# A change to a kernel

A Trainium2 kernel in Tile for eight cores. Each change is traced through the code before it is run; then its result is given, and at the end why.

## The inputs

From the reference program:

~~~python
kernel_name = 'mk_decoder_postln_d1_seqx_r8_4dee4f'
~~~

The reference program's inputs, by name, type and shape, before any split over the cores:

~~~text
x: bfloat16 [16, 56, 128]
ctx_768: bfloat16 [16, 1500, 96]
L0_attn_in_proj_w: bfloat16 [128, 288]
L0_attn_conv_w: bfloat16 [4, 1, 288]
L0_attn_conv_b: bfloat16 [288]
L0_attn_theta: bfloat16 [1, 1, 32, 4, 4]
L0_attn_decay_slopes: bfloat16 [28]
L0_attn_anchor_slopes: bfloat16 [4]
L0_attn_score_scale: bfloat16 [32]
L0_attn_deriv_logits: bfloat16 [3]
L0_attn_norm_scale: bfloat16 [32]
L0_attn_W_re: bfloat16 [16, 4]
L0_attn_W_im: bfloat16 [16, 4]
L0_attn_out_proj_w: bfloat16 [128, 128]
L0_xattn_Wq: bfloat16 [128, 128]
L0_xattn_bq: bfloat16 [128]
L0_xattn_Wk: bfloat16 [96, 128]
L0_xattn_bk: bfloat16 [128]
L0_xattn_Wv: bfloat16 [96, 128]
L0_xattn_bv: bfloat16 [128]
L0_ffn_Wr: bfloat16 [8, 128]
L0_ffn_br: bfloat16 [8]
L0_ffn_W1: bfloat16 [8, 512, 128]
L0_ffn_b1: bfloat16 [8, 512]
L0_ffn_W2: bfloat16 [8, 128, 512]
L0_ffn_b2: bfloat16 [8, 128]
L0_ffn_gamma: bfloat16 [128]
L0_ffn_beta: bfloat16 [128]
~~~

## The kernel

This version passes the check below.

~~~python
import math
import concourse.bass as bass
import concourse.tile as tile
from concourse import mybir
ACT = mybir.ActivationFunctionType
OP = mybir.AluOpType
AX = mybir.AxisListType
F32 = mybir.dt.float32
F16 = mybir.dt.float16
BF = mybir.dt.bfloat16
E = mybir.EngineType
U32 = mybir.dt.uint32
I32 = mybir.dt.int32
SHARD = ("core_a", "core_b", "hbm")
MAGIC = 12582912.0
TWO_PI = 6.283185
T = 128
C = 112
def input_shard_spec():
    return {
        "x": (SHARD, None, None),
        "ctx_768": (SHARD, None, None),
        "L0_ffn_W1": (SHARD, None, None),
        "L0_ffn_b1": (SHARD, None),
        "L0_ffn_W2": (SHARD, None, None),
    }
def bcast(ap, parts):
    return ap.unsqueeze(0).broadcast_to([parts] + list(ap.shape))
def kernel(tc: tile.TileContext, ins: dict, outs: list) -> None:
    nc = tc.nc
    V, S, G, PE, SY = nc.vector, nc.scalar, nc.gpsimd, nc.tensor, nc.sync
    ins = {k: v[tuple(slice(None) for _ in v.shape)] for k, v in ins.items()}
    A = {k[8:]: v for k, v in ins.items() if k.startswith("L0_attn_")}
    X = {k[9:]: v for k, v in ins.items() if k.startswith("L0_xattn_")}
    Fn = {k[7:]: v for k, v in ins.items() if k.startswith("L0_ffn_")}
    x_in, ctx_in, out = ins["x"], ins["ctx_768"], outs[0][:, :, :]
    groups = [list(range(8))]
    with (
        tc.tile_pool(name="sb", bufs=1) as sb,
        tc.tile_pool(name="ps", bufs=1, space=bass.MemoryType.PSUM) as ps,
        tc.manual_schedule(engines={E.PE, E.Activation, E.DVE, E.SP}),
    ):
        def st(shape, dt, name):
            return sb.tile(shape, dt, name=name)
        psum = ps.tile([128, 8, 512], F32, name="psum")
        def pt(bank, shape, dt=F32):
            v = psum[0:shape[0], bank]
            v = v.bitcast(BF) if dt == BF else v
            v = v[:, 0:math.prod(shape[1:])]
            if len(shape) == 3:
                v = v.rearrange("p (a b) -> p a b", a=shape[1])
            if len(shape) == 4:
                v = v.rearrange("p (a b c) -> p a b c", a=shape[1], b=shape[2])
            return v
        x_bf = st([56, 2, 128], BF, "x_bf")
        SY.dma_start(out=x_bf[:], in_=x_in.rearrange("b l d -> l b d"))
        cw = st([4, 288], BF, "cw")
        S.dma_start(out=cw[:], in_=A["conv_w"].rearrange("j o c -> j (o c)"))
        S.preload_act_table_set("natural_log_exp_and_others")
        w_in = st([128, 288], BF, "w_in")
        SY.dma_start(out=w_in[:], in_=A["in_proj_w"])
        sl = st([T, 32], BF, "sl")
        SY.dma_start(out=sl[:, 0:28], in_=bcast(A["decay_slopes"], T))
        SY.dma_start(out=sl[:, 28:32], in_=bcast(A["anchor_slopes"], T))
        ssc = st([T, 32], BF, "ssc")
        SY.dma_start(out=ssc[:], in_=bcast(A["score_scale"], T))
        dl = st([T, 3], BF, "dl")
        SY.dma_start(out=dl[:], in_=bcast(A["deriv_logits"], T))
        th = st([T, 512], BF, "th")
        SY.dma_start(out=th[:], in_=bcast(A["theta"].flatten(), T))
        wq = st([128, 128], BF, "wq")
        SY.dma_start(out=wq[:], in_=X["Wq"])
        wk = st([96, 128], BF, "wk")
        SY.dma_start(out=wk[:], in_=X["Wk"])
        wo = st([128, 128], BF, "wo")
        SY.dma_start(out=wo[:], in_=A["out_proj_w"])
        w1 = st([128, 4, 128], BF, "w1")
        SY.dma_start(out=w1[:], in_=Fn["W1"].rearrange("e (p c) d -> p (e c) d", c=4))
        b1 = st([128, 4], BF, "b1")
        SY.dma_start(out=b1[:], in_=Fn["b1"].rearrange("e (p c) -> p (e c)", c=4))
        ctr = st([125, 2, 12, 96], BF, "ctr")
        SY.dma_start(out=ctr[:].rearrange("p b c d -> p b (c d)"), in_=ctx_in.rearrange("b (p c) d -> p b (c d)", c=12))
        w2 = st([128, 512], BF, "w2")
        SY.dma_start(out=w2[:], in_=Fn["W2"].rearrange("e d f -> d (e f)"))
        bq = st([128, 1], BF, "bq")
        SY.dma_start(out=bq[:], in_=X["bq"].unsqueeze(1))
        wv = st([96, 128], BF, "wv")
        SY.dma_start(out=wv[:], in_=X["Wv"])
        bvb = st([T, 128], BF, "bvb")
        SY.dma_start(out=bvb[:], in_=bcast(X["bv"], T))
        wr = st([8, 128], BF, "wr")
        SY.dma_start(out=wr[:], in_=Fn["Wr"])
        br = st([T, 8], BF, "br")
        SY.dma_start(out=br[:], in_=bcast(Fn["br"], T))
        b2 = st([8, 128], BF, "b2")
        SY.dma_start(out=b2[:], in_=Fn["b2"])
        gam = st([T, 128], BF, "gam")
        SY.dma_start(out=gam[:], in_=bcast(Fn["gamma"], T))
        bet = st([T, 128], BF, "bet")
        SY.dma_start(out=bet[:], in_=bcast(Fn["beta"], T))
        pool_order = tc.manual_schedule(engines={E.Pool})
        pool_order.__enter__()
        wz = st([128, 128], BF, "wz")
        V.memset(wz[:], 0.0)
        p_warm = pt(7, [128, 128])
        def warm(n):
            for _ in range(n):
                PE.matmul(p_warm[:], wz[:], wz[:], start=True, stop=True)
        idb = st([128, 128], BF, "idb")
        V.memset(idb[:], 1.0)
        G.affine_select(out=idb[:], in_=idb[:], pattern=[[1, 128]], compare_op=OP.is_equal,
                        fill=0.0, base=0, channel_multiplier=-1)
        par = st([T, 1], I32, "par")
        G.iota(par[:], pattern=[[0, 1]], base=0, channel_multiplier=1)
        cb = st([1, 288], BF, "cb")
        G.dma_start(out=cb[:], in_=A["conv_b"].unsqueeze(0))
        wri = st([4, 2, 16], BF, "wri")
        for r, k in enumerate(("W_re", "W_im")):
            G.dma_start(out=wri[:, r], in_=A[k].rearrange("(h m) o -> h (m o)", h=4))
        nsb = st([4, 2, 4], BF, "nsb")
        G.dma_start(out=nsb[:], in_=A["norm_scale"].rearrange("(r h m) -> h r m", r=2, h=4))
        xT = st([128, 128], BF, "xT")
        V.memset(xT[:], 0.0)
        zx, zg, zs = st([128, 131], BF, "zx"), st([128, 131], BF, "zg"), st([32, 131], BF, "zs")
        for z in (zx, zg, zs):
            V.memset(z[:, 0:3], 0.0)
        yg = st([128, T], BF, "yg")
        V.memset(yg[:], 0.0)
        ones = st([1, 128], BF, "ones")
        V.memset(ones[:], 1.0)
        epst = st([128, 1], F32, "epst")
        V.memset(epst[:], 1e-5)
        hpi = st([T, 1], F32, "hpi")
        V.memset(hpi[:], math.pi / 2)
        lnb = st([128, 1], F32, "lnb")
        V.memset(lnb[:], -10.0 * math.log(2.0))
        r2c = st([T, 128], BF, "r2c")
        tri = st([T, T], BF, "tri")
        V.memset(tri[:], 1.0)
        blk = st([128, 32, 4], BF, "blk")
        V.memset(blk[:], 1.0)
        pos0 = st([T, 1], I32, "pos0")
        V.tensor_scalar(pos0[:], par[:], 63, None, OP.bitwise_and)
        npos = st([T, 32], F32, "npos")
        V.tensor_scalar(npos[:, 0:28], pos0[:].broadcast_to([T, 28]), 55.0, -55.0, OP.min, OP.add)
        V.tensor_scalar(npos[:, 28:32], pos0[:].broadcast_to([T, 4]), 55.0, -1.0, OP.min, OP.mult)
        sel = st([4, 32, 4], BF, "sel")
        V.tensor_scalar(sel[:], idb[0:4, 0:4].unsqueeze(1).broadcast_to([4, 32, 4]), -1.0, None, OP.mult)
        cen = st([128, 128], BF, "cen")
        V.tensor_scalar(cen[:], idb[:], -1.0 / 128, None, OP.add)
        idf = st([128, 128], F32, "idf")
        V.tensor_copy(idf[:], idb[:])
        G.affine_select(out=tri[:], in_=tri[:], pattern=[[1, T]], compare_op=OP.is_ge,
                        fill=0.0, base=0, channel_multiplier=-1)
        G.memset(tri[0:64, 64:128], 0.0)
        cwT = st([128, 3, 4], F32, "cwT")
        dg = st([128, 4, 128], BF, "dg")
        wns4 = st([4, 8, 4], BF, "wns4")
        def pool_dg():
            G.tensor_tensor(dg[:], idb[:].unsqueeze(1).broadcast_to([128, 4, 128]), cwT[:, 1].unsqueeze(2).broadcast_to([128, 4, 128]), OP.mult)
        def pool_wns4():
            G.tensor_tensor(wns4[:], wri[:].rearrange("p r (m o) -> p (r m) o", o=4),
                            nsb[:].rearrange("p r m -> p (r m)").unsqueeze(2).broadcast_to([4, 8, 4]), OP.mult)
        def pool_blk():
            G.affine_select(out=blk[:], in_=blk[:], pattern=[[-4, 32], [0, 4]], compare_op=OP.is_ge,
                            fill=0.0, base=0, channel_multiplier=1)
            G.affine_select(out=blk[:], in_=blk[:], pattern=[[4, 32], [0, 4]], compare_op=OP.is_ge,
                            fill=0.0, base=3, channel_multiplier=-1)
        p_wn = pt(4, [128, 32], F32)
        wns = st([128, 8, 4], BF, "wns")
        bd = st([128, 8, 32, 4], BF, "bd")
        wn_mm = lambda: PE.matmul(p_wn[:], sel[:].rearrange("p k h -> p (k h)"), wns4[:].rearrange("p r o -> p (r o)"), start=True, stop=True)
        wn_cp = lambda: V.tensor_copy(wns[:].rearrange("p r o -> p (r o)"), p_wn[:])
        def pool_bd(r):
            G.tensor_tensor(bd[:, 4 * r:4 * r + 4], blk[:].unsqueeze(1).broadcast_to([128, 4, 32, 4]),
                            wns[:, 4 * r:4 * r + 4].unsqueeze(2).broadcast_to([128, 4, 32, 4]), OP.mult)
        w1m = st([128, 4, 128], BF, "w1m")
        def make_w1m():
            G.tensor_tensor(w1m[:, :, 0:127], w1[:, :, 0:127], w1[:, :, 127:128].broadcast_to([128, 4, 127]), OP.subtract)
            G.tensor_copy(w1m[:, :, 127], b1[:])
        bqx = st([128, 128], BF, "bqx")
        iot = st([T, 8], F32, "iot")
        warm(6)
        p_xT = pt(0, [128, 2, 64], BF)
        for b in range(2):
            PE.transpose(p_xT[:, b, 0:56], x_bf[:, b], idb[0:56, 0:56])
        p_cw = pt(3, [128, 3, 4], BF)
        for n in (2, 0, 1):
            c = min(128, 288 - 128 * n)
            PE.transpose(p_cw[0:c, n], cw[:, 128 * n:128 * n + c], idb[0:4, 0:4])
        V.tensor_copy(xT[:].rearrange("d (b l) -> d b l", b=2)[:, :, 0:56], p_xT[:, :, 0:56])
        V.tensor_copy(cwT[0:32, 2], p_cw[0:32, 2])
        V.tensor_copy(cwT[:, 0:2], p_cw[:, 0:2])
        ds = st([32, 4, 32], BF, "ds")
        V.tensor_tensor(ds[:], idb[0:32, 0:32].unsqueeze(1).broadcast_to([32, 4, 32]), cwT[0:32, 2].unsqueeze(2).broadcast_to([32, 4, 32]), OP.mult)
        dx = st([128, 4, 128], BF, "dx")
        for j in range(4):
            V.tensor_scalar(dx[:, j], idb[:], cwT[:, 0, j:j + 1], None, OP.mult)
        pool_dg()
        xTv = xT[:]
        p_zs, p_zx, p_zg = pt(4, [32, T]), pt(0, [128, T]), pt(6, [128, T])
        PE.matmul(p_zs[:], w_in[:, 256:288], xTv, start=True, stop=True)
        PE.matmul(p_zx[:], w_in[:, 0:128], xTv, start=True, stop=True)
        PE.matmul(p_zg[:], w_in[:, 128:256], xTv, start=True, stop=True)
        S.copy(zs[:, 3:131], p_zs[:])
        S.copy(zx[:, 3:131], p_zx[:])
        na = st([T, 32], F32, "na")
        S.activation(na[:], sl[:], ACT.Abs)
        sp = st([T, 32], F32, "sp")
        V.scalar_tensor_tensor(sp[:], sl[:], 0.0, npos[:], OP.max, OP.mult)
        p_sr = pt(5, [T, 32], F32)
        p_x = pt(1, [T, 128], F32)
        p_g = pt(2, [128, 2, 56])
        for j in range(4):
            PE.matmul(p_sr[:], zs[:, j:j + T], ds[:, j], start=j == 0, stop=False)
        PE.matmul(p_sr[:], ones[:], cb[:, 256:288], start=False, stop=True)
        PE.matmul(p_x[:], ones[:], cb[:, 0:128], start=True, stop=False)
        for j in range(4):
            PE.matmul(p_x[:], zx[:, j:j + T], dx[:, j], start=False, stop=j == 3)
        warm(8)
        spe = st([T, 32], F32, "spe")
        S.activation(spe[:], na[:], ACT.Exp, scale=-1.0)
        spl = st([T, 32], F32, "spl")
        S.activation(spl[:], spe[:], ACT.Ln, bias=1.0)
        S.copy(zg[:, 3:131], p_zg[:])
        s1 = st([T, 32], F32, "s1")
        V.tensor_tensor(s1[:], p_sr[:], ssc[:], OP.mult)
        s2 = st([T, 32], F32, "s2")
        V.tensor_scalar(s2[:], s1[:], 20.0, -20.0, OP.min, OP.max)
        dmx = st([T, 1], F32, "dmx")
        V.tensor_reduce(dmx[:], dl[:], AX.X, OP.max, negate=True)
        dec = st([T, 32], F32, "dec")
        V.tensor_tensor(dec[:], spl[:], npos[:], OP.mult)
        s3 = st([T, 32], F32, "s3")
        V.tensor_tensor(s3[:], s2[:], sp[:], OP.add)
        arg = st([T, 32], F32, "arg")
        V.tensor_tensor(arg[:], dec[:], s3[:], OP.add)
        de = st([T, 3], F32, "de")
        dsum = st([T, 1], F32, "dsum")
        S.activation(de[:], dl[:], ACT.Exp, bias=dmx[:], accum_out=dsum[:])
        pwx = st([T, 32, 4], BF, "pwx")
        S.activation(pwx[:], arg[:].unsqueeze(2).broadcast_to([T, 32, 4]), ACT.Exp)
        S.preload_act_table_set("silu_and_others")
        ph = st([T, 4, 128], F32, "ph")
        rr = st([T, 4, 128], F32, "rr")
        uu = st([T, 4, 128], F16, "uu")
        ua = st([T, 4, 128], F16, "ua")
        sc = st([T, 2, 2, 2, 128], BF, "sc")
        rem = st([T, 2, 4, 128], BF, "rem")
        thv = th[:].rearrange("t (k m) -> t m k", m=4)
        hsl = [slice(0, 2), slice(2, 4)]
        i16 = mybir.dt.int16
        xv = st([T, 128], F32, "xv")
        V.tensor_copy(xv[:], p_x[:])
        for hs in hsl:
            V.scalar_tensor_tensor(ph[:, hs], xv[:].unsqueeze(1).broadcast_to([T, 2, 128]), 1.0 / (2 * math.pi), thv[:, hs], OP.mult, OP.mult)
        for hs in hsl:
            V.tensor_scalar(rr[:, hs], ph[:, hs], MAGIC, MAGIC, OP.add, OP.subtract)
        pl = st([T, 3, 128], F32, "pl")
        pp = st([T, 128], BF, "pp")
        G.tensor_scalar(pl[:, 0], xv[:], de[:, 2:3], de[:, 1:2], OP.mult, OP.subtract)
        G.tensor_tensor(pl[:, 1], pl[:, 0], xv[:], OP.mult)
        pool_wns4()
        G.tensor_scalar(pl[:, 2], pl[:, 1], de[:, 0:1], None, OP.subtract)
        G.tensor_tensor(pp[:], pl[:, 2], pwx[:].rearrange("t k h -> t (k h)"), OP.mult)
        pool_blk()
        for hs in hsl:
            V.tensor_tensor(uu[:, hs], ph[:, hs], rr[:, hs], OP.subtract)
            V.tensor_scalar(ua[:, hs].bitcast(i16), uu[:, hs].bitcast(i16), 0x7FFF, None, OP.bitwise_and)
        for h, hs in enumerate(hsl):
            S.activation(sc[:, h, 1], uu[:, hs], ACT.Sin, scale=TWO_PI)
            S.activation(sc[:, h, 0], ua[:, hs], ACT.Sin, scale=-TWO_PI, bias=hpi[:])
        scl = 1.0 / math.sqrt(128.0)
        tri3 = tri[:].rearrange("p (b l) -> p b l", b=2)[:, :, 0:56]
        p_den = pt(3, [128, 2, 56])
        PE.matmul(p_den, pwx[:].rearrange("t k h -> t (k h)"), tri3, start=True, stop=True)
        p_den = pt(3, [128, C])
        warm(3)
        for j in range(4):
            PE.matmul(p_g, dg[:, j], zg[:, j:j + T].rearrange("p (b l) -> p b l", b=2)[:, :, 0:56], start=j == 0, stop=False)
        PE.matmul(p_g, cb[:, 128:256], ones[:].rearrange("p (b l) -> p b l", b=2)[:, :, 0:56], start=False, stop=True)
        p_g = pt(2, [128, C])
        ctxT = st([96, 2, 12, 125], BF, "ctxT")
        def ctx_tr(i):
            p = pt((5, 6, 4)[i], [96, 2, 4, 128], BF)
            for b in range(2):
                for c in range(4):
                    PE.transpose(p[:, b, c, 0:125], ctr[:, b, 4 * i + c], idb[0:125, 0:125])
            return p
        p_w3 = pt(6, [128, 3, 128], F32)
        PE.matmul(p_w3[:, 0], wq[:], cen[:], start=True, stop=True)
        PE.matmul(p_w3[:, 1], wo[:], idb[:], start=True, stop=True)
        PE.matmul(p_w3[:, 2, 0:96], wk[:], idb[0:96, 0:96], start=True, stop=True)
        wn_mm()
        warm(13)
        wn_cp()
        pool_bd(0)
        pool_bd(1)
        G.tensor_copy(bqx[:], bq[:].broadcast_to([128, 128]))
        make_w1m()
        wrc = st([8, 128], F32, "wrc")
        wrm = st([8, 2], F32, "wrm")
        wrT = st([128, 8], F32, "wrT")
        G.iota(iot[:], pattern=[[1, 8]], base=0, channel_multiplier=0, allow_small_or_imprecise_dtypes=True)
        gt = st([128, C], F32, "gt")
        S.activation(gt[:], p_g[:], ACT.Silu)
        S.preload_act_table_set("natural_log_exp_and_others")
        dn = st([128, C], F32, "dn")
        V.tensor_scalar(dn[:], p_den[:], 1e-4, dsum[:], OP.max, OP.mult)
        dn3 = st([128, C], F32, "dn3")
        V.scalar_tensor_tensor(dn3[:], dn[:], 32e-5, dn[:], OP.mult, OP.mult)
        for h in range(2):
            V.tensor_tensor(rem[:, h], sc[:, h].rearrange("t r m k -> t (r m) k"), pp[:].unsqueeze(1).broadcast_to([T, 4, 128]), OP.mult)
        num = st([128, 2, 4, C], BF, "num")
        sq = st([128, 2, 4, C], BF, "sq")
        p_n = []
        for h in range(2):
            p = pt(h, [128, 4, C])
            for m in range(4):
                PE.matmul(p[:, m].rearrange("p (b l) -> p b l", b=2), rem[:, h, m], tri3, start=True, stop=True)
            p_n.append(p)
        V.tensor_copy(num[:, 0], p_n[0][:])
        S.activation(sq[:, 1], p_n[1][:], ACT.Square)
        V.tensor_tensor(sq[:, 0], num[:, 0], num[:, 0], OP.mult)
        V.tensor_copy(num[:, 1], p_n[1][:])
        w3 = st([128, 3, 128], BF, "w3")
        wqT, woT, wkT = w3[:, 0], w3[:, 1], w3[:, 2, 0:96]
        S.copy(w3[:].rearrange("p a b -> p (a b)")[:, 0:352], p_w3[:].rearrange("p a b -> p (a b)")[:, 0:352])
        wrj = st([8, 128], F32, "wrj")
        S.activation(wrj[:], wr[:], ACT.Copy, accum_out=wrm[:, 0:1])
        G.tensor_scalar(wrm[:, 1:2], wrm[:, 0:1], -1.0 / 128, None, OP.mult)
        G.tensor_scalar(wrc[:], wr[:], wrm[:, 1:2], None, OP.add)
        pool_order.__exit__(None, None, None)
        p_t0 = ctx_tr(0)
        p_y = pt(2, [128, C])
        p_ms = pt(3, [128, C])
        blkf = blk[:].rearrange("p k o -> p (k o)")
        def y_mm(h):
            for n, (r, m) in enumerate([(0, 0), (0, 1), (1, 0), (1, 1)]):
                PE.matmul(p_y[:], bd[:, 4 * r + 2 * h + m].rearrange("p k o -> p (k o)"), num[:, h, 2 * r + m],
                          start=h == 0 and n == 0, stop=h == 1 and n == 3)
        PE.matmul(p_ms[:], idf[:], dn3[:], start=True, stop=False)
        for n in range(4):
            PE.matmul(p_ms[:], blkf, sq[:, 0, n], start=False, stop=False)
        for n in range(4):
            PE.matmul(p_ms[:], blkf, sq[:, 1, n], start=False, stop=n == 3)
        p_a = pt(4, [128, 96], F32)
        PE.matmul(p_a[:], wqT, wkT, start=True, stop=True)
        wa = st([128, 96], BF, "wa")
        y_mm(0)
        y_mm(1)
        wsh = st([128, 8, 128], BF, "wsh")
        wall = st([128, 8, 8, 128], BF, "wall")
        cwo = st([128, 2, 96], BF, "cwo")
        lv = st([128, C], F32, "lv")
        S.activation(lv[:], p_ms[:], ACT.Ln, scale=2.0 ** -25)
        S.copy(wa[:], p_a[:])
        gr = st([128, C], F32, "gr")
        S.activation(gr[:], lv[:], ACT.Exp, scale=-0.5, bias=lnb[:])
        p_b = pt(4, [128, 2, 96], F32)
        PE.matmul(p_b[:, 0], woT, wa[:], start=True, stop=True)
        PE.matmul(p_b[:, 1], bqx[:], wkT, start=True, stop=True)
        S.copy(cwo[:], p_b[:])
        S.copy(ctxT[:, :, 0:4], p_t0[:, :, :, 0:125])
        yg0 = st([128, C], F32, "yg0")
        V.tensor_tensor(yg0[:], p_y[:], gt[:], OP.mult)
        yg3 = lambda v: v.rearrange("p (b l) -> p b l", b=2)
        V.tensor_tensor(yg3(yg[:])[:, :, 0:56], yg3(yg0[:]), yg3(gr[:]), OP.mult)
        p_o = pt(0, [T, 128], F32)
        PE.matmul(p_o[:], xTv, idb[:], start=True, stop=False)
        p_q = pt(1, [96, T], F32)
        PE.matmul(p_q[:], wa[:], xTv, start=True, stop=False)
        p_t1 = ctx_tr(1)
        PE.matmul(p_o[:], yg[:], wo[:], start=False, stop=True)
        PE.matmul(p_q[:], cwo[:, 0], yg[:], start=False, stop=False)
        p_t2 = ctx_tr(2)
        p_w = pt(5, [128, 8, 128], BF)
        for c in range(4):
            PE.transpose(p_w[:, c], w1m[:, c], idb[:])
            PE.transpose(p_w[:, 4 + c], w2[:, c::4], idb[:])
        cnt = [0]
        def stats(src, eps=epst[:]):
            i = cnt[0] = cnt[0] + 1
            bs = st([T, 6], F32, f"bs{i}")
            V.bn_stats(bs[:], src)
            mv = st([T, 2], F32, f"mv{i}")
            V.bn_aggr(mv[:], bs[:])
            l = st([T, 1], F32, f"ll{i}")
            S.activation(l[:], mv[:, 1:2], ACT.Ln, bias=eps)
            return mv, l
        def rstd(l):
            rs = st([T, 1], F32, f"rs{cnt[0]}")
            S.activation(rs[:], l[:], ACT.Exp, scale=-0.5)
            return rs
        mv1, l1 = stats(p_o[:])
        V.tensor_copy(ctxT[:, :, 4:8], p_t1[:, :, :, 0:125])
        sd1 = st([T, 1], F32, "sd1")
        S.activation(sd1[:], l1[:], ACT.Exp, scale=0.5)
        rs1 = rstd(l1)
        zc = st([T, 96], BF, "zc")
        V.tensor_scalar(zc[:], cwo[:, 1], sd1[:], None, OP.mult)
        PE.matmul(p_q[:], zc[:], idb[:], start=False, stop=True)
        p_wr = pt(6, [128, 8], F32)
        PE.transpose(p_wr[:], wrc[:], idf[0:8, 0:8])
        S.copy(ctxT[:, :, 8:12], p_t2[:, :, :, 0:125])
        qk = st([96, T], BF, "qk")
        V.tensor_scalar(qk[:], p_q[:], scl, None, OP.mult)
        V.tensor_copy(wrT[:], p_wr[:])
        S.copy(wsh[:], p_w[:])
        with tc.collective(replica_groups=groups, shared_outs=[wall[:]], sems=1) as cc:
            (recv,) = cc.sems
            inc = cc.remote_dma_broadcast_einops(wall[:].rearrange("p e c f -> p e (c f)"), wsh[:].rearrange("p c f -> p (c f)"),
                                                 remote_sem=recv, repeat="R p f -> S p R f")
            cc.wait_inc(recv, inc, acquire=[wall[:]])
        nm = st([T, 3], F32, "nm")
        nb = st([T, 3], F32, "nb")
        ssum = st([T, 3], F32, "ssum")
        ex = st([T, 12, 125], BF, "ex")
        exT = st([125, 12, T], BF, "exT")
        octT = st([96, 3, T], BF, "octT")
        x1 = st([T, 128], F32, "x1")
        x1v = st([T, 128], F32, "x1v")
        p_s = [pt(b, [T, 500]) for b in (2, 3, 1)]
        p_e = [pt(b, [125, 4, T], BF) for b in (4, 6, 5)]
        p_oc = [pt(b, [96, T]) for b in (2, 3, 0)]
        p_O = [pt(b, [T, 128]) for b in (1, 2, 3)]
        def scores(i):
            for b in range(2):
                PE.matmul(p_s[i][64 * b:64 * b + 64], qk[:, 64 * b:64 * b + 64], ctxT[:, b, 4 * i:4 * i + 4].rearrange("d c p -> d (c p)"),
                          start=True, stop=True)
        def smax(i):
            V.tensor_reduce(nm[:, i:i + 1], p_s[i], AX.X, OP.max, negate=True)
            if i == 0:
                V.tensor_tensor(nb[:, 0:1], nm[:, 0:1], rs1[:], OP.mult)
            else:
                V.scalar_tensor_tensor(nb[:, i:i + 1], nm[:, i:i + 1], rs1[:], nb[:, i - 1:i], OP.mult, OP.min)
        def sexp(i):
            S.activation(ex[:, 4 * i:4 * i + 4].rearrange("q c p -> q (c p)"), p_s[i], ACT.Exp, bias=nb[:, i:i + 1],
                         scale=rs1[:], accum_out=ssum[:, i:i + 1])
        def extr(i):
            for c in range(4):
                PE.transpose(p_e[i][:, c], ex[:, 4 * i + c], idb[:])
        def excp(i, ts=slice(0, T)):
            V.tensor_copy(exT[:, 4 * i:4 * i + 4, ts], p_e[i][:, :, ts])
        def pctx(i, bs=(0, 1)):
            for b in bs:
                for c in range(4):
                    PE.matmul(p_oc[i][:, 64 * b:64 * b + 64], ctr[:, b, 4 * i + c], exT[:, 4 * i + c, 64 * b:64 * b + 64], start=c == 0, stop=c == 3)
        def pv(i):
            PE.matmul(p_O[i], octT[:, i], wv[:], start=True, stop=True)
        V.tensor_scalar(x1[:], p_o[:], mv1[:, 0:1], rs1[:], OP.subtract, OP.mult)
        scores(0)
        scores(1)
        scores(2)
        warm(10)
        smax(0)
        sexp(0)
        smax(1)
        sexp(1)
        smax(2)
        sexp(2)
        ff = st([T, 2], F32, "ff")
        S.activation(ff[:], nb[:, 0:2], ACT.Exp, scale=-1.0, bias=nb[:, 2:3])
        extr(0)
        warm(6)
        excp(0)
        extr(1)
        warm(2)
        V.tensor_tensor(x1v[:], x1[:], bvb[:], OP.add)
        excp(1)
        pctx(0)
        extr(2)
        S.copy(octT[:, 0], p_oc[0])
        pctx(1)
        sa = st([T, 3], F32, "sa")
        V.scalar_tensor_tensor(sa[:, 0:1], ssum[:, 0:1], ff[:, 0:1], ssum[:, 2:3], OP.mult, OP.add)
        excp(2, slice(0, 64))
        V.scalar_tensor_tensor(sa[:, 1:2], ssum[:, 1:2], ff[:, 1:2], sa[:, 0:1], OP.mult, OP.add)
        excp(2, slice(64, T))
        S.copy(octT[:, 1], p_oc[1])
        pv(0)
        pctx(2, (0,))
        pctx(2, (1,))
        pv(1)
        o0 = st([T, 128], F32, "o0")
        S.activation(o0[:], p_O[0], ACT.Copy, scale=ff[:, 0:1])
        S.copy(octT[:, 2], p_oc[2])
        a0 = st([T, 128], F32, "a0")
        V.scalar_tensor_tensor(a0[:], x1v[:], sa[:, 1:2], o0[:], OP.mult, OP.add)
        a1 = st([T, 128], F32, "a1")
        V.scalar_tensor_tensor(a1[:], p_O[1], ff[:, 1:2], a0[:], OP.mult, OP.add)
        warm(3)
        pv(2)
        warm(9)
        r2 = st([T, 128], F32, "r2")
        V.tensor_tensor(r2[:], p_O[2], a1[:], OP.add)
        V.scalar_tensor_tensor(sa[:, 2:3], sa[:, 1:2], 1e-5, sa[:, 1:2], OP.mult, OP.mult)
        mv2, l2 = stats(r2[:], sa[:, 2:3])
        S.activation(r2c[:, 127:128], l2[:], ACT.Exp, scale=0.5)
        p_r2 = pt(4, [128, T], F32)
        PE.transpose(p_r2[:], r2[:], idf[:])
        warm(6)
        r2T = st([128, T], F32, "r2T")
        V.tensor_copy(r2T[:], p_r2[:])
        V.tensor_scalar(r2c[:, 0:127], r2[:, 0:127], mv2[:, 0:1], None, OP.subtract)
        rs2 = rstd(l2)
        p_lg = pt(6, [T, 8], F32)
        PE.matmul(p_lg[:], r2T[:], wrT[:], start=True, stop=True)
        p_x2b = pt(1, [128, T], BF)
        PE.transpose(p_x2b[:], r2c[:], idb[:])
        x2T = st([128, T], BF, "x2T")
        S.copy(x2T[:], p_x2b[:])
        warm(2)
        hT = st([128, 8, 4, T], BF, "hT")
        p_h = [None] * 8
        def first(e):
            p_h[e] = pt((0, 2, 3, 1)[e % 4], [128, 4, T])
            for c in range(4):
                PE.matmul(p_h[e][:, c], wall[:, e, c], x2T[:], start=True, stop=True)
        def relu(e, eng):
            if eng is S:
                S.activation(hT[:, e], p_h[e][:], ACT.Relu)
            else:
                V.tensor_scalar(hT[:, e], p_h[e][:], 0.0, None, OP.max)
        p_oe = [None] * 8
        def second(e):
            p_oe[e] = pt((5, 4, 6)[e % 3], [T, 128])
            for c in range(4):
                PE.matmul(p_oe[e][:], hT[:, e, c], wall[:, e, 4 + c], start=c == 0, stop=c == 3)
        x2 = st([T, 128], F32, "x2")
        xbt = st([T, 128], F32, "xbt")
        lg = st([T, 8], F32, "lg")
        V.scalar_tensor_tensor(lg[:], p_lg[:], rs2[:], br[:], OP.mult, OP.add)
        mx = st([T, 8], F32, "mx")
        V.max(mx[:], lg[:])
        nm1 = st([T, 1], F32, "nm1")
        V.tensor_scalar(nm1[:], mx[:, 0:1], -1.0, None, OP.mult)
        ix = st([T, 8], U32, "ix")
        V.max_index(ix[:], mx[:], lg[:])
        ew = st([T, 1], F32, "ew")
        S.activation(ew[:], mx[:, 1:2], ACT.Exp, bias=nm1[:])
        G.tensor_scalar(x2[:], r2[:], mv2[:, 0:1], rs2[:], OP.subtract, OP.mult)
        G.tensor_tensor(xbt[:], x2[:], bet[:], OP.add)
        ixf = st([T, 2], F32, "ixf")
        V.tensor_copy(ixf[:], ix[:, 0:2])
        ra = st([T, 8], F32, "ra")
        rb = st([T, 8], F32, "rb")
        rw = st([T, 8], F32, "rw")
        rwb = st([T, 8], F32, "rwb")
        ew1 = st([T, 1], F32, "ew1")
        V.tensor_scalar(ew1[:], ew[:], 1.0, None, OP.add)
        V.tensor_scalar(ra[:], iot[:], ixf[:, 0:1], None, OP.is_equal)
        tw1 = st([T, 1], F32, "tw1")
        V.reciprocal(tw1[:], ew1[:])
        V.tensor_scalar(rb[:], iot[:], ixf[:, 1:2], ew[:], OP.is_equal, OP.mult)
        rab = st([T, 8], F32, "rab")
        V.tensor_tensor(rab[:], ra[:], rb[:], OP.add)
        V.tensor_scalar(rw[:], rab[:], tw1[:], rs2[:], OP.mult, OP.mult)
        V.tensor_scalar(rwb[:], rab[:], tw1[:], None, OP.mult)
        acc = [None, None]
        def combine(e):
            old, nacc = acc[e % 2], st([T, 128], F32, f"acc{e}")
            V.scalar_tensor_tensor(nacc[:], p_oe[e], rw[:, e:e + 1], old, OP.mult, OP.add)
            acc[e % 2] = nacc[:]
        accb = st([T, 128], F32, "accb")
        acc[0], acc[1] = x2[:], accb[:]
        p_rT = psum[0:8, 7, 128:256]
        p_b2 = psum[0:T, 7, 256:384]
        rT = st([8, T], BF, "rT")
        for e in range(4):
            first(e)
        relu(0, S)
        relu(1, S)
        second(0)
        first(4)
        PE.transpose(p_rT, rwb[:], idf[:])
        relu(2, S)
        relu(3, V)
        second(1)
        first(5)
        S.copy(rT[:], p_rT)
        PE.matmul(p_b2, rT[:], b2[:], start=True, stop=True)
        relu(4, S)
        S.copy(accb[:], p_b2)
        combine(0)
        second(2)
        first(6)
        combine(1)
        relu(5, S)
        second(3)
        relu(6, S)
        first(7)
        relu(7, S)
        for e in range(4, 8):
            combine(e - 2)
            second(e)
        combine(6)
        combine(7)
        accs = st([T, 128], F32, "accs")
        V.tensor_tensor(accs[:], acc[0], acc[1], OP.add)
        acc = accs[:]
        mv3, l3 = stats(acc)
        rs3 = rstd(l3)
        y4 = st([T, 128], F32, "y4")
        V.scalar_tensor_tensor(y4[:], acc, mv3[:, 0:1], gam[:], OP.subtract, OP.mult)
        y5 = st([T, 128], F32, "y5")
        V.scalar_tensor_tensor(y5[:], y4[:], rs3[:], xbt[:], OP.mult, OP.add)
        mv4, l4 = stats(y5[:])
        rs4 = rstd(l4)
        mine = st([T, 128], BF, "mine")
        V.tensor_scalar(mine[:], y5[:], mv4[:, 0:1], rs4[:], OP.subtract, OP.mult)
        every = st([64, 8, 2, 128], BF, "every")
        with tc.collective(replica_groups=groups, shared_outs=[every[:]], sems=1) as cc:
            (recv,) = cc.sems
            inc = cc.remote_dma_broadcast_einops(every[:], mine[:], remote_sem=recv, repeat="R (p q) f -> S p R q f", sizes={"q": 2})
            cc.wait_inc(recv, inc, acquire=[every[:]])
        for b in range(2):
            (SY, S)[b].dma_start(out=out.rearrange("(r b) (l q) d -> b l r (q d)", b=2, q=2)[b],
                                 in_=every[32 * b:32 * b + 28].rearrange("p r q d -> p r (q d)"))
~~~

## The check

Each version is built for the chip and then run in the instruction-level simulator with its race detector on. The run must end, and the outputs must be finite and agree with the reference within bounds. A version can fail by a data race, a semaphore race, a deadlock, NaN or inf, wrong values, a read of memory that it has not written, or a refusal by the build. The simulator fills memory that was never written with NaN and refuses most reads of bytes that still belong to an earlier tile. Tile gives a tile its slot at its first write; tiles of one tag take their slots in the order in which the code first writes them, while other ready work may be reordered; a deadlock over slots is found when the kernel is built.

## Change 1, to the kernel above

~~~diff
--- before.py
+++ after.py
@@ -68,18 +68,23 @@
         SY.dma_start(out=dl[:], in_=bcast(A["deriv_logits"], T))
         th = st([T, 512], BF, "th")
         SY.dma_start(out=th[:], in_=bcast(A["theta"].flatten(), T))
+        wri = st([4, 2, 16], BF, "wri")
+        for r, k in enumerate(("W_re", "W_im")):
+            SY.dma_start(out=wri[:, r], in_=A[k].rearrange("(h m) o -> h (m o)", h=4))
+        nsb = st([4, 2, 4], BF, "nsb")
+        SY.dma_start(out=nsb[:], in_=A["norm_scale"].rearrange("(r h m) -> h r m", r=2, h=4))
         wq = st([128, 128], BF, "wq")
         SY.dma_start(out=wq[:], in_=X["Wq"])
         wk = st([96, 128], BF, "wk")
         SY.dma_start(out=wk[:], in_=X["Wk"])
         wo = st([128, 128], BF, "wo")
         SY.dma_start(out=wo[:], in_=A["out_proj_w"])
+        ctr = st([125, 2, 12, 96], BF, "ctr")
+        SY.dma_start(out=ctr[:].rearrange("p b c d -> p b (c d)"), in_=ctx_in.rearrange("b (p c) d -> p b (c d)", c=12))
         w1 = st([128, 4, 128], BF, "w1")
         SY.dma_start(out=w1[:], in_=Fn["W1"].rearrange("e (p c) d -> p (e c) d", c=4))
         b1 = st([128, 4], BF, "b1")
         SY.dma_start(out=b1[:], in_=Fn["b1"].rearrange("e (p c) -> p (e c)", c=4))
-        ctr = st([125, 2, 12, 96], BF, "ctr")
-        SY.dma_start(out=ctr[:].rearrange("p b c d -> p b (c d)"), in_=ctx_in.rearrange("b (p c) d -> p b (c d)", c=12))
         w2 = st([128, 512], BF, "w2")
         SY.dma_start(out=w2[:], in_=Fn["W2"].rearrange("e d f -> d (e f)"))
         bq = st([128, 1], BF, "bq")
@@ -114,11 +119,6 @@
         G.iota(par[:], pattern=[[0, 1]], base=0, channel_multiplier=1)
         cb = st([1, 288], BF, "cb")
         G.dma_start(out=cb[:], in_=A["conv_b"].unsqueeze(0))
-        wri = st([4, 2, 16], BF, "wri")
-        for r, k in enumerate(("W_re", "W_im")):
-            G.dma_start(out=wri[:, r], in_=A[k].rearrange("(h m) o -> h (m o)", h=4))
-        nsb = st([4, 2, 4], BF, "nsb")
-        G.dma_start(out=nsb[:], in_=A["norm_scale"].rearrange("(r h m) -> h r m", r=2, h=4))
         xT = st([128, 128], BF, "xT")
         V.memset(xT[:], 0.0)
         zx, zg, zs = st([128, 131], BF, "zx"), st([128, 131], BF, "zg"), st([32, 131], BF, "zs")
@@ -153,6 +153,10 @@
         G.affine_select(out=tri[:], in_=tri[:], pattern=[[1, T]], compare_op=OP.is_ge,
                         fill=0.0, base=0, channel_multiplier=-1)
         G.memset(tri[0:64, 64:128], 0.0)
+        G.affine_select(out=blk[:], in_=blk[:], pattern=[[-4, 32], [0, 4]], compare_op=OP.is_ge,
+                        fill=0.0, base=0, channel_multiplier=1)
+        G.affine_select(out=blk[:], in_=blk[:], pattern=[[4, 32], [0, 4]], compare_op=OP.is_ge,
+                        fill=0.0, base=3, channel_multiplier=-1)
         cwT = st([128, 3, 4], F32, "cwT")
         dg = st([128, 4, 128], BF, "dg")
         wns4 = st([4, 8, 4], BF, "wns4")
@@ -161,11 +165,6 @@
         def pool_wns4():
             G.tensor_tensor(wns4[:], wri[:].rearrange("p r (m o) -> p (r m) o", o=4),
                             nsb[:].rearrange("p r m -> p (r m)").unsqueeze(2).broadcast_to([4, 8, 4]), OP.mult)
-        def pool_blk():
-            G.affine_select(out=blk[:], in_=blk[:], pattern=[[-4, 32], [0, 4]], compare_op=OP.is_ge,
-                            fill=0.0, base=0, channel_multiplier=1)
-            G.affine_select(out=blk[:], in_=blk[:], pattern=[[4, 32], [0, 4]], compare_op=OP.is_ge,
-                            fill=0.0, base=3, channel_multiplier=-1)
         p_wn = pt(4, [128, 32], F32)
         wns = st([128, 8, 4], BF, "wns")
         bd = st([128, 8, 32, 4], BF, "bd")
@@ -217,7 +216,11 @@
         PE.matmul(p_x[:], ones[:], cb[:, 0:128], start=True, stop=False)
         for j in range(4):
             PE.matmul(p_x[:], zx[:, j:j + T], dx[:, j], start=False, stop=j == 3)
-        warm(8)
+        for j in range(4):
+            PE.matmul(p_g, dg[:, j], zg[:, j:j + T].rearrange("p (b l) -> p b l", b=2)[:, :, 0:56], start=j == 0, stop=False)
+        PE.matmul(p_g, cb[:, 128:256], ones[:].rearrange("p (b l) -> p b l", b=2)[:, :, 0:56], start=False, stop=True)
+        p_g = pt(2, [128, C])
+        warm(6)
         spe = st([T, 32], F32, "spe")
         S.activation(spe[:], na[:], ACT.Exp, scale=-1.0)
         spl = st([T, 32], F32, "spl")
@@ -233,8 +236,10 @@
         V.tensor_tensor(dec[:], spl[:], npos[:], OP.mult)
         s3 = st([T, 32], F32, "s3")
         V.tensor_tensor(s3[:], s2[:], sp[:], OP.add)
+        xv = st([T, 128], F32, "xv")
         arg = st([T, 32], F32, "arg")
         V.tensor_tensor(arg[:], dec[:], s3[:], OP.add)
+        V.tensor_copy(xv[:], p_x[:])
         de = st([T, 3], F32, "de")
         dsum = st([T, 1], F32, "dsum")
         S.activation(de[:], dl[:], ACT.Exp, bias=dmx[:], accum_out=dsum[:])
@@ -250,36 +255,26 @@
         thv = th[:].rearrange("t (k m) -> t m k", m=4)
         hsl = [slice(0, 2), slice(2, 4)]
         i16 = mybir.dt.int16
-        xv = st([T, 128], F32, "xv")
-        V.tensor_copy(xv[:], p_x[:])
         for hs in hsl:
-            V.scalar_tensor_tensor(ph[:, hs], xv[:].unsqueeze(1).broadcast_to([T, 2, 128]), 1.0 / (2 * math.pi), thv[:, hs], OP.mult, OP.mult)
+            V.scalar_tensor_tensor(ph[:, hs], p_x[:].unsqueeze(1).broadcast_to([T, 2, 128]), 1.0 / (2 * math.pi), thv[:, hs], OP.mult, OP.mult)
         for hs in hsl:
             V.tensor_scalar(rr[:, hs], ph[:, hs], MAGIC, MAGIC, OP.add, OP.subtract)
-        pl = st([T, 3, 128], F32, "pl")
+        pl = st([T, 2, 128], F32, "pl")
         pp = st([T, 128], BF, "pp")
         G.tensor_scalar(pl[:, 0], xv[:], de[:, 2:3], de[:, 1:2], OP.mult, OP.subtract)
         G.tensor_tensor(pl[:, 1], pl[:, 0], xv[:], OP.mult)
         pool_wns4()
-        G.tensor_scalar(pl[:, 2], pl[:, 1], de[:, 0:1], None, OP.subtract)
-        G.tensor_tensor(pp[:], pl[:, 2], pwx[:].rearrange("t k h -> t (k h)"), OP.mult)
-        pool_blk()
-        for hs in hsl:
-            V.tensor_tensor(uu[:, hs], ph[:, hs], rr[:, hs], OP.subtract)
-            V.tensor_scalar(ua[:, hs].bitcast(i16), uu[:, hs].bitcast(i16), 0x7FFF, None, OP.bitwise_and)
-        for h, hs in enumerate(hsl):
-            S.activation(sc[:, h, 1], uu[:, hs], ACT.Sin, scale=TWO_PI)
-            S.activation(sc[:, h, 0], ua[:, hs], ACT.Sin, scale=-TWO_PI, bias=hpi[:])
+        V.tensor_tensor(uu[:, 0:2], ph[:, 0:2], rr[:, 0:2], OP.subtract)
+        V.tensor_scalar(ua[:, 0:2].bitcast(i16), uu[:, 0:2].bitcast(i16), 0x7FFF, None, OP.bitwise_and)
+        V.tensor_tensor(uu[:, 2:4], ph[:, 2:4], rr[:, 2:4], OP.subtract)
+        V.scalar_tensor_tensor(pp[:], pl[:, 1], de[:, 0:1], pwx[:].rearrange("t k h -> t (k h)"), OP.subtract, OP.mult)
+        V.tensor_scalar(ua[:, 2:4].bitcast(i16), uu[:, 2:4].bitcast(i16), 0x7FFF, None, OP.bitwise_and)
         scl = 1.0 / math.sqrt(128.0)
         tri3 = tri[:].rearrange("p (b l) -> p b l", b=2)[:, :, 0:56]
         p_den = pt(3, [128, 2, 56])
         PE.matmul(p_den, pwx[:].rearrange("t k h -> t (k h)"), tri3, start=True, stop=True)
         p_den = pt(3, [128, C])
         warm(3)
-        for j in range(4):
-            PE.matmul(p_g, dg[:, j], zg[:, j:j + T].rearrange("p (b l) -> p b l", b=2)[:, :, 0:56], start=j == 0, stop=False)
-        PE.matmul(p_g, cb[:, 128:256], ones[:].rearrange("p (b l) -> p b l", b=2)[:, :, 0:56], start=False, stop=True)
-        p_g = pt(2, [128, C])
         ctxT = st([96, 2, 12, 125], BF, "ctxT")
         def ctx_tr(i):
             p = pt((5, 6, 4)[i], [96, 2, 4, 128], BF)
@@ -287,11 +282,11 @@
                 for c in range(4):
                     PE.transpose(p[:, b, c, 0:125], ctr[:, b, 4 * i + c], idb[0:125, 0:125])
             return p
+        wn_mm()
         p_w3 = pt(6, [128, 3, 128], F32)
         PE.matmul(p_w3[:, 0], wq[:], cen[:], start=True, stop=True)
         PE.matmul(p_w3[:, 1], wo[:], idb[:], start=True, stop=True)
         PE.matmul(p_w3[:, 2, 0:96], wk[:], idb[0:96, 0:96], start=True, stop=True)
-        wn_mm()
         warm(13)
         wn_cp()
         pool_bd(0)
@@ -304,13 +299,17 @@
         G.iota(iot[:], pattern=[[1, 8]], base=0, channel_multiplier=0, allow_small_or_imprecise_dtypes=True)
         gt = st([128, C], F32, "gt")
         S.activation(gt[:], p_g[:], ACT.Silu)
+        for h, hs in enumerate(hsl):
+            S.activation(sc[:, h, 1], uu[:, hs], ACT.Sin, scale=TWO_PI)
+            S.activation(sc[:, h, 0], ua[:, hs], ACT.Sin, scale=-TWO_PI, bias=hpi[:])
         S.preload_act_table_set("natural_log_exp_and_others")
         dn = st([128, C], F32, "dn")
+        dn3 = st([128, C], F32, "dn3")
+        def make_rem(h):
+            V.tensor_tensor(rem[:, h], sc[:, h].rearrange("t r m k -> t (r m) k"), pp[:].unsqueeze(1).broadcast_to([T, 4, 128]), OP.mult)
+        make_rem(0)
         V.tensor_scalar(dn[:], p_den[:], 1e-4, dsum[:], OP.max, OP.mult)
-        dn3 = st([128, C], F32, "dn3")
-        V.scalar_tensor_tensor(dn3[:], dn[:], 32e-5, dn[:], OP.mult, OP.mult)
-        for h in range(2):
-            V.tensor_tensor(rem[:, h], sc[:, h].rearrange("t r m k -> t (r m) k"), pp[:].unsqueeze(1).broadcast_to([T, 4, 128]), OP.mult)
+        make_rem(1)
         num = st([128, 2, 4, C], BF, "num")
         sq = st([128, 2, 4, C], BF, "sq")
         p_n = []
@@ -320,9 +319,10 @@
                 PE.matmul(p[:, m].rearrange("p (b l) -> p b l", b=2), rem[:, h, m], tri3, start=True, stop=True)
             p_n.append(p)
         V.tensor_copy(num[:, 0], p_n[0][:])
-        S.activation(sq[:, 1], p_n[1][:], ACT.Square)
-        V.tensor_tensor(sq[:, 0], num[:, 0], num[:, 0], OP.mult)
+        S.activation(sq[:, 0], num[:, 0], ACT.Square)
         V.tensor_copy(num[:, 1], p_n[1][:])
+        V.scalar_tensor_tensor(dn3[:], dn[:], 32e-5, dn[:], OP.mult, OP.mult)
+        V.tensor_tensor(sq[:, 1], num[:, 1], num[:, 1], OP.mult)
         w3 = st([128, 3, 128], BF, "w3")
         wqT, woT, wkT = w3[:, 0], w3[:, 1], w3[:, 2, 0:96]
         S.copy(w3[:].rearrange("p a b -> p (a b)")[:, 0:352], p_w3[:].rearrange("p a b -> p (a b)")[:, 0:352])
~~~

### Trace

1. The diff, hunk by hunk.
 - Load hunk: `wri`, `nsb` loads move from the Pool queue to SP, and `ctr` loads before `w1`. Shapes stay [4,2,16], [4,2,4], [125,2,12,96].
 - `blk` hunks: the two `affine_select`s run inline after the `tri` memset; `def pool_blk` and its call go.
 - Matmul hunk: the five `p_g` matmuls (PSUM bank 2, operands `dg`, `zg`, `cb`, `ones`) move up behind the `p_x` matmuls; `warm(8)` becomes `warm(6)`.
 - `xv` hunk: the copy of `p_x` (bank 1) moves after `arg`.
 - Phase hunk: `ph` reads `p_x` directly; `pl` shrinks to two planes; `pp` moves from Pool to Vector; the `uu`/`ua` work is unrolled; the Sin activations leave.
 - `wn_mm` hunk: it precedes the bank 6 `p_w3` matmuls.
 - Sin hunk: the Sins follow the Silu; `make_rem` replaces a loop; `dn3` moves.
 - `sq` hunk: the halves swap engines, and `sq[:, 0]` is now a Square of `num[:, 0]`.

2. Loads. `wri` is written by two SP DMAs, `wri[:, 0]` and `wri[:, 1]`, and `nsb` by one. All three are issued before `pool_wns4()` reads them, and the names are bound before that closure is called. Completion crosses from DMA to Pool, and Tile generates that semaphore from the recorded write and read. `ctr` is first read in `ctx_tr(0)`, far later. Nothing is missing here.

3. `blk`. Is it filled with ones before the selects? `V.memset(blk[:], 1.0)` stands before `pos0`, ahead of the inlined selects. The removed call sat before `pool_bd(0)` and the `p_ms` matmuls, which still come later. The second select reads what the first wrote, partition for partition. Both bounds, 0 <= p-4k and 0 <= 3+4k-p, are unchanged. Closed by the memset line.

4. The moved `p_g` matmuls: names first. `p_g = pt(2, [128, 2, 56])` is bound beside `p_x`, before use. `dg` is written by `pool_dg()`, called before `xTv`. `cb` comes by DMA and `ones` by memset. The accumulation opens with `start=j == 0` and ends with the `cb` matmul at `stop=True`, alone in bank 2. The rebinding `p_g = pt(2, [128, C])` follows, and Silu reads that shape. All of these are present in time.

5. The remaining operand is `zg[:, j:j + T]`, with T = 128. Who writes `zg` before the first of these matmuls? The initial loop writes `V.memset(z[:, 0:3], 0.0)`, columns 0 to 2 only. The other writer is `S.copy(zg[:, 3:131], p_zg[:])`. Before the moved matmuls, the scalar copies are `S.copy(zs[:, 3:131], p_zs[:])` and `S.copy(zx[:, 3:131], p_zx[:])`; neither is `zg`.

6. Where does the `zg` copy sit now? It is outside the changed lines, after `S.activation(spl[:], spe[:], ACT.Ln, bias=1.0)` and before `s1`. The hunk's order is: `p_x` matmuls, `p_g` matmuls, `warm(6)`, `spe`, `spl`, then that copy. The hunk offsets agree: the matmul hunk ends three lines further down, and the next hunk begins at 236 against 233, so no unseen edit moves the copy.

7. The reads by hand. The rearrange takes columns j + 64b + l, with l from 0 to 55.
 - j = 0: columns 0 to 55 and 64 to 119. Columns 0 to 2 are zero; 3 to 55 and 64 to 119 have no writer yet.
 - j = 1: columns 1 to 56 and 65 to 120; only 1 and 2 are written.
 - j = 3: columns 3 to 58 and 67 to 122, none written.

8. Could a dependency make the matmul wait for the later copy? Tile derives dependencies from the order in which accesses are traced: a read traced before a write becomes a write-after-read edge, so the copy waits for the matmuls. PE is also under `tc.manual_schedule`, so the code's order is its issue order. The read therefore precedes the write on every schedule, and it is neither a race nor a cycle.

9. What do the bytes hold? `zg` is a single tile in a `bufs=1` pool under its own name, and columns 3 to 130 have had no write in this kernel. The simulator holds NaN there. The `j=0` matmul consumes it, and from there it would spread through `p_g`, `gt`, `yg0` and `yg` to the output. The root event is a read of never-written SBUF by the first `p_g` matmul.

10. Phase hunk. `ph` has one PSUM input, `p_x`, and one SBUF input, `thv`; the Trainium skill allows at most one PSUM tensor input on a Vector instruction. `pp` reads `pl[:, 1]`, `de` and `pwx` from SBUF, so it is legal on Vector, and (pl1 - de0) * pwx equals the former pair of steps. `pl[:, 2]` has no reader left. The Pool chain before it needs `xv`, traced earlier.

11. Sins and table. `uu` and `ua` are both complete before the Sins, and the preload of `natural_log_exp_and_others` still follows them. `make_rem(0)` and `make_rem(1)` come after both `sc` halves and `pp`.

12. `sq` and `dn3`. Square reads `num[:, 0]` after its copy; the Vector product reads `num[:, 1]` after its copy. `dn3` is written before `PE.matmul(p_ms[:], idf[:], dn3[:]...)`. `wn_mm()` writes bank 4, whose earlier `p_zs` was already copied out. These are sound.

13. Weighing. One fault is certain and early: the `p_g` matmuls read `zg[:, 3:]` ahead of its only writer. NaN in later tensors would be its consequence, so the unwritten read ranks first. The forecast is a failure by a read of never-written memory, with NaN spreading as the nearest alternative symptom.

Verdict before the run: it reads memory that it has not written, or goes out of bounds (chance of passing: 3 in 100).

### Result

The version read memory that it had not written, or went out of bounds.

~~~text
concourse.bass_interp.WorkerFailure: Worker process crashed during simulation: 1 (exit code 1), 2 (exit code 1), 4 (exit code 1), 5 (exit code 1), 6 (exit code 1), 7 (exit code 1), 8 (exit code 1)
Worker 1 raised RuntimeError: Attempt to read data for sbuf tensor zg_168 (id: 36) accessed memory that's partially uninitialized
(The other workers' errors are in this exception's `raised`, and on stderr.)
~~~

## Trying a fix

Steps 5 to 9 found this fault: worker 1's `zg_168` (id: 36) is tile `zg`, partially uninitialized because only `zg[:, 0:3]` was set before the moved `p_g` matmuls. The repair hoists its copy behind the `zx` copy, so those matmuls can stay early.

~~~diff
--- before.py
+++ after.py
@@ -204,4 +204,5 @@
         S.copy(zs[:, 3:131], p_zs[:])
         S.copy(zx[:, 3:131], p_zx[:])
+        S.copy(zg[:, 3:131], p_zg[:])
         na = st([T, 32], F32, "na")
         S.activation(na[:], sl[:], ACT.Abs)
@@ -226,5 +227,4 @@
         spl = st([T, 32], F32, "spl")
         S.activation(spl[:], spe[:], ACT.Ln, bias=1.0)
-        S.copy(zg[:, 3:131], p_zg[:])
         s1 = st([T, 32], F32, "s1")
         V.tensor_tensor(s1[:], p_sr[:], ssc[:], OP.mult)
~~~

With the copy traced before the `p_g` matmuls, all 131 columns of `zg` are written, and each matmul waits for the copy. `p_zg` in bank 6 is complete before the copy and is overwritten only by the later `p_w3`. No tile or bank is added. The other operands, `dg`, `cb` and `ones`, have earlier writers. The remaining risk is a hidden second fault, such as the bf16 input of the new squares shifting the values; it looks small. Chance of passing: 93 in 100.

The patched version passed the check.

The run confirms that the read is gone and outputs agree; it was not run on a chip. The patch cures the fault, keeping `p_g` early. `Abs`, `Exp` and `Ln` now queue behind the `zg` copy. Leaving the copy below `spl` and tracing the `p_g` matmuls after it would also put the write before the reads. "Overwritten only by the later `p_w3`" is false: `ctx_tr(1)` and others reuse bank 6. "Each matmul waits" holds for the `cb` one by queue order. Of the squares, `sq[:, 1]` alone changed input.

## Why change 1 failed

The deciding rule is the language's: dependencies follow traced accesses, so a read traced before a write makes the write wait for the read. The copy could not be pulled ahead. Before the change the `p_g` matmuls stood behind `p_den` and `warm(3)`, below the copy.

A chip would be harmed (not run): the matmuls would take leftover SBUF bytes, and `p_g` feeds `gt`, then `yg0` and the output.

The trace in hindsight. The forecast was right. Steps 5 to 8 decided it, and they hold. The result settles the choice that steps 9 and 13 left between a refused read and NaN spreading: the read was refused at `zg`, so no NaN went on into `p_g`. The patched version passed with the hunks of steps 2, 3 and 10 to 12 unchanged, which supports their closures in the simulator, though no run tested one of them alone.

To carry over. When matmuls are moved earlier in a Tile kernel, find every writer of each operand's columns in traced order; a copy left below the new place becomes a later write that waits for the read, not its source.
